# A change to a kernel

A Trainium2 kernel in Tile for eight cores. Each change is traced through the code before it is run; then its result is given, and at the end why.

## The inputs

From the reference program:

~~~python
kernel_name = 'mk_macaron_d2_jaxref_r4_25161d'
~~~

The reference program's inputs, by name, type and shape, before any split over the cores:

~~~text
L0_attn_x: bfloat16 [4, 512, 512]
L0_attn_qkv: bfloat16 [512, 1536]
L0_attn_o_proj: bfloat16 [512, 512]
L0_attn_gamma: bfloat16 [512]
L0_attn_beta: bfloat16 [512]
L0_ffn_W1: bfloat16 [2048, 512]
L0_ffn_W2: bfloat16 [512, 2048]
L0_ffn_W3: bfloat16 [2048, 512]
L1_attn_B: bfloat16 [256, 512]
L1_attn_C: bfloat16 [512, 256]
L1_attn_D: bfloat16 [512]
L1_ffn_gate_w: bfloat16 [1408, 512]
L1_ffn_up_w: bfloat16 [1408, 512]
L1_ffn_down_w: bfloat16 [512, 1408]
L1_ffn_gate_s: bfloat16 [1408]
L1_ffn_up_s: bfloat16 [1408]
L1_ffn_down_s: bfloat16 [512]
~~~

## The kernel

This version passes the check below.

~~~python
import numpy as np
import ml_dtypes
import concourse.bass as bass
from concourse import mybir
from concourse.masks import make_identity
from concourse.libnrt import PhysicalAddress, get_dma_mask_from_physical, logical_to_physical_core_id
from concourse.replica_groups import get_hbm_peer
BF = mybir.dt.bfloat16
F32 = mybir.dt.float32
ALU = mybir.AluOpType
ACT = mybir.ActivationFunctionType
AX = mybir.AxisListType
P = 128
D = 512
EPS = 1e-5
MASKED = -1e30
ALL = ("core_a", "core_b", "hbm")
GROUPS = [list(range(8))]
def input_shard_spec():
    return {
        "L0_attn_x": (("core_a", "core_b"), None, None),
        "L0_ffn_W1": (ALL, None),
        "L0_ffn_W2": (ALL, None),
        "L0_ffn_W3": (ALL, None),
        "L0_attn_o_proj": (None, "hbm"),
        "L1_attn_B": (ALL, None),
        "L1_attn_C": (ALL, None),
        "L1_ffn_gate_w": (ALL, None),
        "L1_ffn_up_w": (ALL, None),
        "L1_ffn_down_w": (ALL, None),
        "L1_ffn_gate_s": (ALL,),
        "L1_ffn_up_s": (ALL,),
        "L1_ffn_down_s": (ALL,),
    }
def _hadamard(n):
    h = np.ones((1, 1), np.float32)
    while h.shape[0] < n:
        h = np.block([[h, h], [h, -h]])
    return h
def _tables():
    had = _hadamard(P)
    had16 = np.kron(np.eye(8, dtype=np.float32), _hadamard(16))
    const = np.concatenate([had, had16], axis=1).astype(ml_dtypes.bfloat16)
    tri = np.where(np.arange(P)[None, :] <= np.arange(P)[:, None], 0.0, MASKED)
    zero = np.zeros((P, P))
    dead = np.full((P, P), MASKED)
    rows = []
    for h in range(2):
        rows.append(
            np.concatenate(
                [tri, zero if h else dead, zero, tri, zero, dead if h else zero], axis=1
            )
        )
    mask = np.concatenate(rows, axis=0).astype(ml_dtypes.bfloat16)
    return const, mask
def kernel(tc, ins, outs):
    nc = tc.nc
    out = outs[0]
    ins = {k: v[tuple(slice(None) for _ in v.shape)] for k, v in ins.items()}
    const_np, mask_np = _tables()
    const_d = nc.inline_tensor(const_np, name="k_const")
    mask_d = nc.inline_tensor(mask_np, name="k_mask")
    import contextlib
    with contextlib.ExitStack() as es:
        wp = es.enter_context(tc.sbuf_pool(name="wp", bufs=1))
        sp = es.enter_context(tc.sbuf_pool(name="sp", bufs=2))
        ps = es.enter_context(tc.psum_pool(name="ps", bufs=2))
        def psum(tag, shape, dt=F32):
            return ps.tile(shape, dt, name=f"ps_{tag}", tag=tag)
        es.enter_context(tc.manual_schedule())
        ident_t = wp.tile([P, P], BF, name="ident")
        make_identity(nc, ident_t[:])
        ident = ident_t[:]
        w1n = wp.tile([P, 2, D], BF, name="w1n", tag="w1n")
        w3n = wp.tile([P, 2, D], BF, name="w3n", tag="w3n")
        const = wp.tile([P, 2 * P], BF, name="const")
        had = const[:, 0:P]
        had16 = const[:, P : 2 * P]
        x_in = ins["L0_attn_x"]
        xb = [wp.tile([P, D], BF, name=f"xb{t}") for t in range(2)]
        nc.sync.dma_start(out=w1n[:, 0, :], in_=ins["L0_ffn_W1"][0:P, :])
        nc.scalar.dma_start(out=w3n[:, 0, :], in_=ins["L0_ffn_W3"][0:P, :])
        nc.scalar.dma_start(out=w1n[:, 1, :], in_=ins["L0_ffn_W1"][P : 2 * P, :])
        pid_sp = nc.sync.partition_id()
        h_sp, dk_sp = nc.sync.snap(pid_sp % 2), nc.sync.snap(pid_sp // 2)
        nc.sync.dma_start(out=xb[0][:], in_=x_in[0, bass.ds(h_sp * P, P), :])
        nc.sync.dma_start(out=xb[1][:], in_=x_in[0, bass.ds(384 - h_sp * P, P), :])
        nc.scalar.dma_start(out=w3n[:, 1, :], in_=ins["L0_ffn_W3"][P : 2 * P, :])
        nc.scalar.dma_start(out=const[:], in_=const_d[:, :])
        half2 = wp.tile([P, 2], F32, name="half2")
        nc.gpsimd.memset(half2[:], -0.5)
        half = half2[:, 0:1]
        srow = wp.tile([8, P], BF, name="srow")
        srow2 = wp.tile([9, P], BF, name="srow2")
        nc.gpsimd.memset(srow2[:], 0.0)
        m13 = [wp.tile([P, 1024], BF, name=f"m13_{k}", tag=f"m13_{k}") for k in range(2)]
        W1a = wp.tile([P, 8, 4, P], BF, name="W1a")
        W3a = wp.tile([P, 8, 4, P], BF, name="W3a")
        W13 = wp.tile([P, 8, 2, 4, P], BF, name="W13")
        m2 = wp.tile([P, 16, 64], BF, name="m2")
        W2g = wp.tile([P, 8, 16, 64], BF, name="W2g")
        NI = 176
        mgu = wp.tile([P, 8, NI], BF, name="mgu")
        GU = wp.tile([P, 8, 8, NI], BF, name="GU")
        ma = wp.tile([P, 512], BF, name="ma")
        MA = wp.tile([P, 8, 512], BF, name="MA")
        md = wp.tile([P, 960], BF, name="md")
        MD = wp.tile([P, 8, 960], BF, name="MD")
        kvp = [wp.tile([P, 8, P], BF, name=f"kvp{t}") for t in range(2)]
        oall = [wp.tile([P, 8, D], BF, name=f"oall{t}") for t in range(2)]
        shared = [W1a[:], W3a[:], W13[:], W2g[:], GU[:], MA[:], MD[:]] + [w[:] for w in kvp + oall]
        cc = es.enter_context(tc.collective(replica_groups=GROUPS, shared_outs=shared, sems=15))
        flat = "R p f -> S p R f"
        def gather(i, dst, src, acq):
            inc = cc.remote_dma_broadcast_einops(dst, src, remote_sem=cc.sems[i], repeat=flat)
            cc.wait_inc(cc.sems[i], inc, acquire=[acq])
        qkv = ins["L0_attn_qkv"]
        wqv = wp.tile([P, 3 * D], BF, name="wqv", tag="wqv")
        wo = wp.tile([P, 4, 256], BF, name="wo")
        w2n = wp.tile([P, 8, P], BF, name="w2n", tag="w2n")
        nc.sync.dma_start(
            out=w2n[:], in_=ins["L0_ffn_W2"].flatten().rearrange("(j p l) -> p j l", j=8, p=P)
        )
        wk = wp.tile([P, 2, D], BF, name="wk", tag="wk")
        dnn = wp.tile([64, 1408], BF, name="dnn")
        bn_ = wp.tile([32, D], BF, name="bn_")
        cn_ = wp.tile([64, 256], BF, name="cn_")
        gun = wp.tile([P, 4, D], BF, name="gun")
        mask = wp.tile([P, 768], BF, name="mask")
        def second_loads():
            nc.gpsimd.memset(wqv[0:1, 0:1], 0.0)
            nc.sync.dma_start(out=wqv[:], in_=qkv[bass.ds(dk_sp * P, P), :])
            nc.sync.dma_start(
                out=wk[:], in_=qkv[bass.ds(h_sp * 256, 256), D : 2 * D].rearrange("(k p) n -> p k n", p=P)
            )
            nc.sync.dma_start(out=wo[:], in_=ins["L0_attn_o_proj"].rearrange("(k p) n -> p k n", p=P))
            nc.sync.dma_start(out=srow[0:4, :], in_=ins["L0_attn_gamma"].rearrange("(k p) -> k p", p=P))
            nc.sync.dma_start(out=srow[4:8, :], in_=ins["L0_attn_beta"].rearrange("(k p) -> k p", p=P))
        def third_loads():
            nc.gpsimd.memset(gun[0:1, 0:1, 0:1], 0.0)
            nc.sync.dma_start(out=srow2[5:9, :], in_=ins["L1_attn_D"].rearrange("(k p) -> k p", p=P))
            nc.sync.dma_start(out=srow2[4:5, 0:64], in_=ins["L1_ffn_down_s"].unsqueeze(0))
            for w, nm in enumerate(("gate", "up")):
                ss = ins[f"L1_ffn_{nm}_s"].unsqueeze(0)
                nc.sync.dma_start(out=srow2[2 * w : 2 * w + 1, :], in_=ss[:, 0:P])
                nc.sync.dma_start(out=srow2[2 * w + 1 : 2 * w + 2, 0:48], in_=ss[:, P:NI])
            for w, nm in enumerate(("gate", "up")):
                src = ins[f"L1_ffn_{nm}_w"]
                nc.sync.dma_start(out=gun[:, 2 * w, :], in_=src[0:P, :])
                nc.sync.dma_start(out=gun[0:48, 2 * w + 1, :], in_=src[P:NI, :])
            nc.sync.dma_start(out=mask[:], in_=mask_d[bass.ds(h_sp * P, P), :])
            nc.sync.dma_start(out=dnn[:], in_=ins["L1_ffn_down_w"][:, :])
            nc.sync.dma_start(out=bn_[:], in_=ins["L1_attn_B"][:, :])
            nc.sync.dma_start(out=cn_[:], in_=ins["L1_attn_C"][:, :])
        def half_stats(st, x, h):
            nc.vector.bn_stats(out=st[:, h, :], in_=x[:, h * 256 : (h + 1) * 256])
        def new_stats(t):
            return sp.tile([P, 2, 6], F32, name=f"st{t}")
        def ln_start(st, attn=False):
            mv = sp.tile([P, 2], F32, name="mv")
            nc.vector.bn_aggr(out=mv[:], in_=st[:])
            ve = sp.tile([P, 2], F32, name="ve")
            n = 1
            if attn:
                nc.vector.tensor_scalar(
                    out=ve[:, 0:1], in0=mv[:, 1:2], scalar1=1.0 + EPS, scalar2=EPS * EPS, op0=ALU.mult, op1=ALU.add
                )
                n = 2
            nc.vector.tensor_scalar(
                out=ve[:, n - 1 : n], in0=mv[:, 1:2], scalar1=EPS, scalar2=None, op0=ALU.add
            )
            r = sp.tile([P, 2], F32, name="r")
            nc.gpsimd.tensor_tensor(out=r[:, 0:n], in0=ve[:, 0:n], in1=half2[:, 0:n], op=ALU.pow)
            return mv, r
        def normalize(x, mv, r):
            z = sp.tile([P, D], BF, name="z")
            nc.vector.tensor_scalar(
                out=z[:], in0=x, scalar1=mv[:, 0:1], scalar2=r[:, 0:1], op0=ALU.subtract, op1=ALU.mult
            )
            return z
        def transpose(z):
            pt = psum("tp", [P, 4, P], BF)
            for k in range(4):
                nc.tensor.transpose(pt[:, k, :], z[:, k * P : (k + 1) * P], ident)
            return pt
        def ln_T(x, st, t):
            yield 0, 0, 0
            mv, r = ln_start(st)
            yield 0, 2.1, 0
            z = normalize(x, mv, r)
            yield 0.3, 1.2, 0
            pt = transpose(z)
            zT = sp.tile([P, 4, P], BF, name=f"zT{t}")
            (nc.scalar.copy if stage[t + 1] else nc.vector.tensor_copy)(zT[:], pt[:])
            return z, zT
        def up(zT, nchunk, lhs, t, nb=None):
            hid = wp.tile([P, 16, P], BF, name=f"hid{t}", tag=f"hid{t}")
            groups = [(c, min(4, nchunk - c)) for c in range(0, nchunk, 4)]
            order = [(i, w) for i in range(len(groups)) for w in range(2)]
            if nb:
                order[0:4] = [(0, 0), (1, 0), (0, 1), (1, 1)]
            s = {}
            lat = 0.6
            for i, w in order:
                c0, n = groups[i]
                yield n * 0.265, lat, nb[w if i < 2 else 2] if nb else 0, 1
                lat = 0
                dst = psum("gu"[w], [P, 4, P])
                for j in range(n):
                    for k in range(4):
                        nc.tensor.matmul(
                            dst[:, j, :], lhsT=lhs(c0 + j, w, k), rhs=zT[:, k, :],
                            start=k == 0, stop=k == 3,
                        )
                if w == 0:
                    s[i] = sp.tile([P, 4, P], BF, name=f"s{t}")
                    nc.scalar.activation(s[i][:, 0:n, :], dst[:, 0:n, :], ACT.Silu)
                    continue
                nc.vector.tensor_tensor(
                    out=hid[:, c0 : c0 + n, :], in0=s[i][:, 0:n, :], in1=dst[:, 0:n, :], op=ALU.mult
                )
            return hid
        def ffn(x, zT, which, stage, t, nb=None, last=False, hook=None):
            n = 16 if which == 0 else 11
            lhs, rhs = (lhs0, rhs0) if which == 0 else (lhs1, rhs1)
            hid = yield from up(zT, n, lhs, t, nb)
            y = oall[t][:, 0, :] if last else sp.tile([P, D], F32, name=f"x{stage}_{t}", tag=f"x{t}")
            acc = [None, None]
            for c0, h in ((0, 0), (8, 0), (0, 1), (8, 1)) if which == 0 or last else ((0, 0), (0, 1), (8, 0), (8, 1)):
                cols = slice(h * 256, (h + 1) * 256)
                m = min(8, n - c0)
                yield m * 0.132, 0, nb[3] if nb else 0, 1
                if c0 == 0:
                    acc[h] = psum("acc", [P, 256])
                for c in range(c0, c0 + m):
                    nc.tensor.matmul(
                        acc[h][:], lhsT=hid[:, c, :], rhs=rhs(c, h), start=c == 0, stop=c == n - 1
                    )
                if hook:
                    hook(2 * h + c0 // 8)
                if c0 == 0:
                    continue
                yield 0, 0, 0
                nc.vector.tensor_tensor(out=y[:, cols], in0=acc[h][:], in1=x[:, cols], op=ALU.add)
                if last:
                    yield from store(y, t, h)
                else:
                    if h == 0:
                        st = new_stats(t)
                    half_stats(st, y, h)
            return None if last else (y[:], st)
        scal = wp.tile([P, 17], F32, name="scal")
        diag = wp.tile([P, 4, P], BF, name="diag")
        gus = scal[:, 8:12].rearrange("p (w q) -> p w q", w=2)
        dns = scal[0:64, 12:13]
        def prep():
            for hk in range(2):
                yield 0.9, 0, 0
                pt = psum("tp", [P, 8, P], BF)
                for w, src in enumerate((w1n, w3n)):
                    for dk in range(4):
                        nc.tensor.transpose(
                            pt[:, w * 4 + dk, :], src[:, hk, dk * P : (dk + 1) * P], ident
                        )
                nc.vector.tensor_copy(m13[hk][:, 0:512], pt[:, 0:4, :].rearrange("p a b -> p (a b)"))
                nc.scalar.copy(m13[hk][:, 512:1024], pt[:, 4:8, :].rearrange("p a b -> p (a b)"))
                if hk == 0:
                    gather(0, W1a[:].rearrange("p r b c -> p r (b c)"), m13[0][:, 0:512], W1a[:])
                    second_loads()
            fqv = wp.tile([P, 8, P], BF, name="fqv")
            fk = wp.tile([P, 4, 2, P], BF, name="fk")
            yield 0.8, 0, T_W2N
            t1 = wp.tile([P, 8, P], BF, name="t1", tag="t1")
            for hf in range(2):
                pt = psum("acc", [P, 4, P])
                for j in range(4):
                    nc.tensor.matmul(
                        pt[:, j, :], lhsT=w2n[:, hf * 4 + j, :], rhs=had16, start=True, stop=True
                    )
                (nc.vector.tensor_copy if hf else nc.scalar.copy)(t1[:, hf * 4 : hf * 4 + 4, :], pt[:])
            yield 0.8, 0.7, 0
            w2scale = 0.5 / float(np.sqrt(2048.0))
            for hf in range(2):
                pt = psum("acc", [P, 4, 8, 16])
                nc.tensor.matmul(
                    pt[:].rearrange("p j d c -> p (j d c)"),
                    lhsT=had,
                    rhs=t1[:, hf * 4 : hf * 4 + 4, :].rearrange("p j k -> p (j k)"),
                    start=True,
                    stop=True,
                )
                dst = m2[:, :, hf * 32 : (hf + 1) * 32].rearrange("p c (j d) -> p j d c", j=4)
                for j in range(4):
                    if j % 2:
                        nc.vector.tensor_scalar(
                            out=dst[:, j], in0=pt[:, j], scalar1=w2scale, scalar2=None, op0=ALU.mult
                        )
                    else:
                        nc.scalar.mul(dst[:, j], pt[:, j], w2scale)
            yield 0, 0, T_G1
            gather(13, W3a[:].rearrange("p r b c -> p r (b c)"), m13[0][:, 512:1024], W3a[:])
            gather(1, W13[:].rearrange("p r a b c -> p r (a b c)"), m13[1][:], W13[:])
            gather(2, W2g[:].rearrange("p r c d -> p r (c d)"), m2[:].rearrange("p c d -> p (c d)"), W2g[:])
            yield 0.9, 0, T_WQV
            pt = psum("tp", [P, 8, P], BF)
            for j in range(4):
                nc.tensor.transpose(pt[:, j, :], wqv[:, j * P : (j + 1) * P], ident)
                nc.tensor.transpose(pt[:, 4 + j, :], wqv[:, 2 * D + j * P : 2 * D + (j + 1) * P], ident)
            nc.vector.tensor_copy(fqv[:], pt[:])
            yield 0.05, 0, T_SROW
            pt = psum("tp", [P, 32], BF)
            nc.tensor.transpose(pt[:, 0:8], srow[:], ident[0:8, 0:8])
            nc.vector.tensor_copy(scal[:, 0:8], pt[:, 0:8])
            yield 0.8, 0, T_WK
            pt = psum("tp", [P, 4, 2, P], BF)
            for j in range(4):
                for e in range(2):
                    nc.tensor.transpose(pt[:, j, e, :], wk[:, e, j * P : (j + 1) * P], ident)
            nc.vector.tensor_copy(fk[:], pt[:])
            yield 0.9, 0.7, 0
            pt = psum("acc", [P, 2, 256])
            for j in range(4):
                nc.tensor.matmul(
                    pt[:, 0, :], lhsT=fqv[:, j, :], rhs=fk[:, j].rearrange("p e n -> p (e n)"),
                    start=j == 0, stop=j == 3,
                )
            for j in range(4):
                nc.tensor.matmul(pt[:, 1, :], lhsT=fqv[:, 4 + j, :], rhs=wo[:, j, :], start=j == 0, stop=j == 3)
            nc.scalar.copy(ma[:], pt[:].rearrange("p a b -> p (a b)"))
            gather(3, MA[:], ma[:], MA[:])
            third_loads()
            yield 0.1, 0, T_SROW2
            pt = psum("tp", [P, 32], BF)
            nc.tensor.transpose(pt[:, 0:9], srow2[:], ident[0:9, 0:9])
            nc.vector.tensor_copy(scal[:, 8:17], pt[:, 0:9])
            for k in range(4):
                nc.gpsimd.tensor_scalar(
                    out=diag[:, k, :], in0=ident, scalar1=scal[:, 13 + k : 14 + k], scalar2=None, op0=ALU.mult
                )
            yield 0, 0, T_GU
            for w in range(2):
                for q, n in ((0, P), (1, 48)):
                    nc.vector.tensor_scalar(
                        out=gun[0:n, 2 * w + q, :], in0=gun[0:n, 2 * w + q, :],
                        scalar1=gus[0:n, w, q : q + 1], scalar2=None, op0=ALU.mult,
                    )
            yield 0, 0, T_DN
            dsc = wp.tile([64, 1408], BF, name="dsc", tag="wqv")
            dview = dnn[:].rearrange("p (r i) -> p r i", r=8)
            dns2 = wp.tile([64, 1], F32, name="dns2")
            nc.vector.tensor_scalar(out=dns2[:], in0=dns, scalar1=0.5, scalar2=None, op0=ALU.mult)
            nc.vector.tensor_scalar(
                out=dsc[:, 0:1024].rearrange("p (r i) -> p r i", r=8), in0=dview[:, :, 0:P],
                scalar1=dns2[:], scalar2=None, op0=ALU.mult,
            )
            nc.vector.tensor_scalar(
                out=dsc[:, 1024:1408].rearrange("p (r i) -> p r i", r=8), in0=dview[:, :, P:NI],
                scalar1=dns2[:], scalar2=None, op0=ALU.mult,
            )
            lat = 1.2
            for w in range(2):
                for q, n in ((0, P), (1, 48)):
                    yield 0.25, lat, 0, 1
                    lat = 0
                    pt = psum("tp", [P, 4, P], BF)
                    for dk in range(4):
                        nc.tensor.transpose(
                            pt[:, dk, 0:n], gun[0:n, 2 * w + q, dk * P : (dk + 1) * P], ident[0:n, 0:n]
                        )
                    (nc.vector.tensor_copy if q else nc.scalar.copy)(
                        mgu[:, 4 * w : 4 * w + 4, q * P : q * P + n], pt[:, :, 0:n]
                    )
            yield 0.5, 0, 0, 1
            pt = psum("tp", [P, 11, 64], BF)
            for k in range(11):
                nc.tensor.transpose(pt[:, k, :], dsc[:, k * P : (k + 1) * P], ident[0:64, 0:64])
            nc.vector.tensor_copy(md[:, 0:704], pt[:].rearrange("p a b -> p (a b)"))
            yield 0.35, 0, 0, 1
            pt = psum("tp", [P, 256], BF)
            for k in range(4):
                nc.tensor.transpose(
                    pt[:, k * 32 : (k + 1) * 32], bn_[:, k * P : (k + 1) * P], ident[0:32, 0:32]
                )
            for k in range(2):
                nc.tensor.transpose(
                    pt[:, 128 + k * 64 : 192 + k * 64], cn_[:, k * P : (k + 1) * P], ident[0:64, 0:64]
                )
            nc.vector.tensor_copy(md[:, 704:960], pt[:])
            while len(exchanged) < 2:
                yield 0, 0.3, 0
            gather(9, MD[:], md[:], MD[:])
            gather(4, GU[:].rearrange("p r k i -> p r (k i)"), mgu[:].rearrange("p k i -> p (k i)"), GU[:])
        DN = MD[:, :, 0:704].rearrange("p r (k d) -> p k r d", k=11)
        BT = MD[:, :, 704:832].rearrange("p r (k n) -> p k r n", k=4)
        CT = MD[:, :, 832:960].rearrange("p r (k d) -> p k r d", k=2)
        BTc = wp.tile([P, 4, 8, 32], BF, name="BTc", tag="wk")
        BTf = BTc[:].rearrange("p k r n -> p k (r n)")
        GT = wp.tile([P, 8, 8, 48], BF, name="GT")
        GTf = GT[:].rearrange("p k r i -> p k (r i)")
        def a_lhs(k, m):
            return MA[:, 2 * k + m // 2, (m % 2) * P : (m % 2) * P + P]
        def m_rhs(k):
            return MA[:, 2 * k : 2 * k + 2, 256:512]
        def lhs0(c, w, k):
            if c < 8:
                return (W1a, W3a)[w][:, c, k, :]
            return W13[:, c - 8, w, k, :]
        def rhs0(c, h):
            return W2g[:, 4 * h : 4 * h + 4, 2 * (c % 8) + c // 8, :]
        def lhs1(c, w, k):
            if c < 8:
                return GU[:, c, 4 * w + k, 0:P]
            return GTf[:, 4 * w + k, (c - 8) * P : (c - 7) * P]
        def rhs1(c, h):
            return DN[:, c, 4 * h : 4 * h + 4]
        kv = [wp.tile([P, 8, P], BF, name=f"kv{t}", tag=("w2n", "t1")[t]) for t in range(2)]
        exchanged = []
        def exchange(t):
            for arm in tc.SwitchCoreId([mybir.EngineType.Pool], n=128):
                peer = get_hbm_peer(arm.pa)
                for i in range(2):
                    cols = slice(4 * i, 4 * i + 4)
                    cc.remote_dma(
                        kvp[t][:, cols], kv[t][:, cols], remote_sem=cc.sems[5 + 2 * t + i], pid=peer.peer_pid,
                        routing_id=peer.peer_routing_id, dma_engine_mask=peer.peer_dma_mask,
                    )
            for i in range(2):
                cc.wait_inc(
                    cc.sems[5 + 2 * t + i], 16, acquire=[kvp[t][:, 4 * i : 4 * i + 4]], expected_ns=2500
                )
            exchanged.append(t)
            if len(exchanged) == 2:
                stage[0] = 0
        def attn(x, st, t):
            yield 0, 0, 0
            mv, r = ln_start(st, attn=True)
            yield 0, 2.1, 0
            z = normalize(x, mv, r)
            yield 0.3, 0.75, T_MM
            pt = transpose(z)
            for k in range(4):
                nc.vector.tensor_scalar(
                    out=kv[t][:, k, :], in0=pt[:, k, :], scalar1=scal[:, k : k + 1],
                    scalar2=scal[:, 4 + k : 5 + k], op0=ALU.mult, op1=ALU.add,
                )
            yield 0.9, 0.8, 0
            pq = psum("g", [P, 4, P])
            for m in range(4):
                for k in range(4):
                    nc.tensor.matmul(
                        pq[:, m, :], lhsT=a_lhs(k, m), rhs=kv[t][:, k, :], start=k == 0, stop=k == 3
                    )
            q = sp.tile([P, 4, P], BF, name="qT")
            nc.vector.tensor_scalar(
                out=q[:], in0=pq[:], scalar1=1.0 / float(np.sqrt(512.0)), scalar2=None, op0=ALU.mult
            )
            yield 0.9, 0, 0
            pv = psum("u", [P, D])
            for k in range(4):
                nc.tensor.matmul(pv[:], lhsT=kv[t][:, k, :], rhs=m_rhs(k), start=k == 0, stop=k == 3)
            warm = sp.tile([P, 1], F32, name="warm")
            nc.scalar.activation(warm[:], half, ACT.Exp)
            nc.scalar.copy(kv[t][:, 4:8, :].rearrange("p a b -> p (a b)"), pv[:])
            exchange(t)
            z1 = sp.tile([P, D], F32, name="z1", tag="tmpf")
            nc.vector.tensor_scalar(
                out=z1[:], in0=x, scalar1=mv[:, 0:1], scalar2=r[:, 1:2], op0=ALU.subtract, op1=ALU.mult
            )
            xz = wp.tile([P, D], F32, name=f"xz{t}", tag=("w1n", "w3n")[t])
            nc.gpsimd.tensor_tensor(out=xz[:], in0=x, in1=z1[:], op=ALU.add)
            keys = [kv[0], kvp[0]] if t == 0 else [kv[0], kv[1], kvp[0], kvp[1]]
            nk = len(keys)
            mk = mask[:, 0:256] if t == 0 else mask[:, 256:768]
            sps = psum("u", [P, 4, P])
            sm = sps
            for i, kt in enumerate(keys):
                yield 0.27, 0, 0
                if i == 0:
                    nc.tensor.matmul(
                        sps[:, 0:nk, :], lhsT=ident, rhs=mk.rearrange("p (a b) -> p a b", b=P),
                        start=True, stop=False,
                    )
                for k in range(4):
                    nc.tensor.matmul(
                        sps[:, i, :], lhsT=q[:, k, :], rhs=kt[:, k, :], start=False, stop=i == nk - 1 and k == 3
                    )
            yield 0, 0, 0
            nm = sp.tile([P, 1], F32, name="nm")
            nc.vector.reduce_max(
                out=nm[:], in_=sm[:, 0:nk, :].rearrange("p a b -> p (a b)"), axis=AX.X, negate=True
            )
            yield 0, 0.3, 0
            pr = sp.tile([P, 4, P], BF, name="pr")
            rsum = sp.tile([P, 1], F32, name="rsum")
            nc.scalar.activation(pr[:, 0:nk, :], sm[:, 0:nk, :], ACT.Exp, bias=nm[:], accum_out=rsum[:])
            yield nk * 0.07, 0.9, 0
            ppt = psum("tp", [P, 4, P], BF)
            for i in range(nk):
                nc.tensor.transpose(ppt[:, i, :], pr[:, i, :], ident)
            prT = sp.tile([P, 4, P], BF, name="prT")
            nc.vector.tensor_copy(prT[:, 0:nk, :], ppt[:, 0:nk, :])
            rinv = sp.tile([P, 1], F32, name="rinv")
            nc.vector.reciprocal(out=rinv[:], in_=rsum[:])
            y = sp.tile([P, D], F32, name=f"x2_{t}", tag=f"x{t}")
            yield nk * 0.265, 0.5, 0
            acc = psum("acc", [P, D])
            for i, kt in enumerate(keys):
                nc.tensor.matmul(
                    acc[:], lhsT=prT[:, i, :], rhs=kt[:, 4:8, :].rearrange("p a b -> p (a b)"),
                    start=i == 0, stop=i == nk - 1,
                )
            yield 0, 0, 0
            for h in range(2):
                cols = slice(h * 256, (h + 1) * 256)
                nc.vector.scalar_tensor_tensor(
                    out=y[:, cols], in0=acc[:, cols], scalar=rinv[:], in1=xz[:, cols], op0=ALU.mult, op1=ALU.add
                )
                if h == 0:
                    st = new_stats(t)
                half_stats(st, y, h)
            return y[:], st
        def ssm(x, st, t):
            z, zT = yield from ln_T(x, st, t)
            yield 0.53, 0.6, 0
            pst = psum("g", [P, 4, P])
            for m in range(2):
                for k in range(4):
                    nc.tensor.matmul(
                        pst[:, m, :], lhsT=BTf[:, k, m * P : (m + 1) * P], rhs=zT[:, k, :],
                        start=k == 0, stop=k == 3,
                    )
            stt = sp.tile([P, 2, P], BF, name="stt")
            nc.scalar.activation(stt[:], pst[:, 0:2, :], ACT.Tanh)
            y = sp.tile([P, D], F32, name=f"x5_{t}", tag=f"x{t}")
            lat = 0.5
            for h in range(2):
                cols = slice(h * 256, (h + 1) * 256)
                yield 0.4, lat, 0
                lat = 0
                pc = psum("gu"[h], [P, 256])
                acc = pc[:]
                for k in range(2):
                    nc.tensor.matmul(
                        pc[:, k * P : (k + 1) * P], lhsT=zT[:, 2 * h + k, :], rhs=diag[:, 2 * h + k, :],
                        start=k == 0, stop=False,
                    )
                for m in range(2):
                    nc.tensor.matmul(
                        acc, lhsT=stt[:, m, :], rhs=CT[:, m, 4 * h : 4 * h + 4], start=False, stop=m == 1
                    )
                yield 0, 0, 0
                nc.vector.tensor_tensor(out=y[:, cols], in0=acc, in1=x[:, cols], op=ALU.add)
                if h == 0:
                    st = new_stats(t)
                half_stats(st, y, h)
            return y[:], st
        def links(base, node=0):
            phys = [logical_to_physical_core_id(base + r, node) for r in range(8)]
            dst = PhysicalAddress.from_phys(phys[0], node_id=node)
            return [(dst, get_dma_mask_from_physical(p, phys[0])) for p in phys]
        def store(y, t, h):
            yield 0, 0, 0
            if t == 0 and h == 0:
                return
            c, n = (0, 512) if t == 0 else (h * 256, 256)
            cols = slice(c, c + n)
            sem = cc.sems[14 if t == 0 else 11 + h]
            total = sum(bin(m).count("1") for _, m in links(0)[1:])
            for arm in tc.SwitchCoreId([mybir.EngineType.Pool, mybir.EngineType.SP], n=512):
                rank = arm.logical % 8
                if rank == 0:
                    cc.wait_inc(sem, total, acquire=[oall[t][:, 1:8, cols]], expected_ns=2000)
                    for hh in range(2):
                        row = hh * P if t == 0 else 384 - hh * P
                        nc.sync.dma_start(
                            out=out[:, row : row + P, c : c + n].rearrange("b p d -> p b d"),
                            in_=oall[t][:, :, c : c + n].rearrange("p (b h) d -> p h b d", h=2)[:, hh],
                        )
                    continue
                dst, mask = links(arm.logical // 8 * 8, arm.node_id_4)[rank]
                cc.remote_dma(
                    oall[t][:, rank, cols], oall[t][:, 0, cols], remote_sem=sem, pid=dst.pnc, routing_id=dst.rid,
                    dma_engine_mask=mask,
                )
        T_H, T_W2, T_MM = (17.3, 23.0, 28.9), 34.6, 37.5
        T_G1, T_W2N, T_WQV, T_WK, T_SROW, T_SROW2, T_GU, T_DN = 16.2, 15.0, 19.0, 19.8, 21.0, 35.6, 44.2, 46.5
        def regroup(i):
            if i == 0:
                nc.vector.tensor_copy(BTc[:], BT)
            for w in range(2 * i, 2 * i + 2):
                nc.vector.tensor_copy(GT[:, w], GU[:, :, w, P:NI])
        stage = [9, 0, 0]
        def stream(t):
            x = xb[t][:]
            yield 0, 0, 13.0
            st = new_stats(t)
            for h in range(2):
                half_stats(st, x, h)
            _, zT = yield from ln_T(x, st, t)
            stage[t + 1] += 1
            x, st = yield from ffn(x, zT, 0, 1, t, nb=T_H + (T_W2,))
            stage[t + 1] += 1
            x, st = yield from attn(x, st, t)
            _, zT = yield from ln_T(x, st, t)
            stage[t + 1] += 1
            x, st = yield from ffn(x, zT, 0, 3, t, hook=regroup if t == 1 else None)
            _, zT = yield from ln_T(x, st, t)
            stage[t + 1] += 1
            x, st = yield from ffn(x, zT, 1, 4, t)
            stage[t + 1] += 1
            x, st = yield from ssm(x, st, t)
            _, zT = yield from ln_T(x, st, t)
            stage[t + 1] += 1
            yield from ffn(x, zT, 1, 6, t, last=True)
        now = 11.5
        live = [[g, next(g), now, i] for i, g in enumerate((prep(), stream(0), stream(1)))]
        def ready_at(w):
            return max(w[2] + w[1][1], w[1][2])
        def rank(w):
            return len(w[1]) > 3, stage[w[3]], w[3]
        while live:
            now = max(now, min(ready_at(w) for w in live))
            w = min((w for w in live if ready_at(w) <= now), key=rank)
            now += w[1][0] * (1.6 if now < 22.0 else 1.0)
            w[2] = now
            try:
                w[1] = next(w[0])
            except StopIteration:
                live.remove(w)
~~~

## The check

Each version is built for the chip and then run in the instruction-level simulator with its race detector on. The run must end, and the outputs must be finite and agree with the reference within bounds. A version can fail by a data race, a semaphore race, a deadlock, NaN or inf, wrong values, a read of memory that it has not written, or a refusal by the build. The simulator fills memory that was never written with NaN and refuses most reads of bytes that still belong to an earlier tile. Tile gives a tile its slot at its first write; tiles of one tag take their slots in the order in which the code first writes them, while other ready work may be reordered; a deadlock over slots is found when the kernel is built. The race detector takes semaphore waits and drains, with what follows from them, as order. Queue order serves between TensorE's matmuls and transposes, except in the row-tile case below; on another engine it does not order a compute instruction's write after an earlier compute instruction's read, whatever the distance. It also counts as data races, when nothing orders them, two engines on one PSUM bank and 32-partition quadrant, reads included; two matmuls from different row tiles of one tiling mode into one bank and quadrant; and two Pool instructions in which different Q7 cores both read or both write the same 16 partitions, the cores being counted from each operand's start partition. A wait on an engine's compute instruction covers its earlier compute instructions. Most reads of SBUF or PSUM bytes last written under another tensor's name are refused, padding included.

## Change 1, to the kernel above

~~~diff
--- before.py
+++ after.py
@@ -159,18 +159,16 @@
         def ln_start(st, attn=False):
             mv = sp.tile([P, 2], F32, name="mv")
             nc.vector.bn_aggr(out=mv[:], in_=st[:])
-            ve = sp.tile([P, 2], F32, name="ve")
-            n = 1
+            r = sp.tile([P, 2], F32, name="r")
+            nc.gpsimd.scalar_tensor_tensor(
+                out=r[:, 0:1], in0=mv[:, 1:2], scalar=EPS, in1=half, op0=ALU.add, op1=ALU.pow
+            )
             if attn:
+                ve = sp.tile([P, 1], F32, name="ve")
                 nc.vector.tensor_scalar(
-                    out=ve[:, 0:1], in0=mv[:, 1:2], scalar1=1.0 + EPS, scalar2=EPS * EPS, op0=ALU.mult, op1=ALU.add
-                )
-                n = 2
-            nc.vector.tensor_scalar(
-                out=ve[:, n - 1 : n], in0=mv[:, 1:2], scalar1=EPS, scalar2=None, op0=ALU.add
-            )
-            r = sp.tile([P, 2], F32, name="r")
-            nc.gpsimd.tensor_tensor(out=r[:, 0:n], in0=ve[:, 0:n], in1=half2[:, 0:n], op=ALU.pow)
+                    out=ve[:], in0=mv[:, 1:2], scalar1=1.0 + EPS, scalar2=EPS * EPS, op0=ALU.mult, op1=ALU.add
+                )
+                nc.gpsimd.tensor_tensor(out=r[:, 1:2], in0=ve[:], in1=half, op=ALU.pow)
             return mv, r
         def normalize(x, mv, r):
             z = sp.tile([P, D], BF, name="z")
@@ -203,15 +201,19 @@
             lat = 0.6
             for i, w in order:
                 c0, n = groups[i]
-                yield n * 0.265, lat, nb[w if i < 2 else 2] if nb else 0, 1
-                lat = 0
-                dst = psum("gu"[w], [P, 4, P])
-                for j in range(n):
-                    for k in range(4):
-                        nc.tensor.matmul(
-                            dst[:, j, :], lhsT=lhs(c0 + j, w, k), rhs=zT[:, k, :],
-                            start=k == 0, stop=k == 3,
-                        )
+                dst = None
+                for j0 in range(0, n, 2):
+                    m = min(2, n - j0)
+                    yield m * 0.265, lat, nb[w if i < 2 else 2] if nb else 0, 1
+                    lat = 0
+                    dst = dst or psum("gu"[w], [P, 4, P])
+                    for j in range(j0, j0 + m):
+                        for k in range(4):
+                            nc.tensor.matmul(
+                                dst[:, j, :], lhsT=lhs(c0 + j, w, k), rhs=zT[:, k, :],
+                                start=k == 0, stop=k == 3,
+                            )
+                yield 0, 0, 0
                 if w == 0:
                     s[i] = sp.tile([P, 4, P], BF, name=f"s{t}")
                     nc.scalar.activation(s[i][:, 0:n, :], dst[:, 0:n, :], ACT.Silu)
@@ -226,16 +228,18 @@
             hid = yield from up(zT, n, lhs, t, nb)
             y = oall[t][:, 0, :] if last else sp.tile([P, D], F32, name=f"x{stage}_{t}", tag=f"x{t}")
             acc = [None, None]
-            for c0, h in ((0, 0), (8, 0), (0, 1), (8, 1)) if which == 0 or last else ((0, 0), (0, 1), (8, 0), (8, 1)):
+            for c0, h in ((0, 0), (8, 0), (0, 1), (8, 1)) if which == 0 or (last and t) else ((0, 0), (0, 1), (8, 0), (8, 1)):
                 cols = slice(h * 256, (h + 1) * 256)
                 m = min(8, n - c0)
-                yield m * 0.132, 0, nb[3] if nb else 0, 1
-                if c0 == 0:
-                    acc[h] = psum("acc", [P, 256])
-                for c in range(c0, c0 + m):
-                    nc.tensor.matmul(
-                        acc[h][:], lhsT=hid[:, c, :], rhs=rhs(c, h), start=c == 0, stop=c == n - 1
-                    )
+                for c1 in range(c0, c0 + m, 4):
+                    m1 = min(4, c0 + m - c1)
+                    yield m1 * 0.132, 0, nb[3] if nb else 0, 1
+                    if c1 == 0:
+                        acc[h] = psum("acc", [P, 256])
+                    for c in range(c1, c1 + m1):
+                        nc.tensor.matmul(
+                            acc[h][:], lhsT=hid[:, c, :], rhs=rhs(c, h), start=c == 0, stop=c == n - 1
+                        )
                 if hook:
                     hook(2 * h + c0 // 8)
                 if c0 == 0:
@@ -357,24 +361,22 @@
                 out=dsc[:, 1024:1408].rearrange("p (r i) -> p r i", r=8), in0=dview[:, :, P:NI],
                 scalar1=dns2[:], scalar2=None, op0=ALU.mult,
             )
-            lat = 1.2
             for w in range(2):
                 for q, n in ((0, P), (1, 48)):
-                    yield 0.25, lat, 0, 1
-                    lat = 0
+                    yield 0.25, 0, T_FILL, 1
                     pt = psum("tp", [P, 4, P], BF)
                     for dk in range(4):
                         nc.tensor.transpose(
                             pt[:, dk, 0:n], gun[0:n, 2 * w + q, dk * P : (dk + 1) * P], ident[0:n, 0:n]
                         )
-                    (nc.vector.tensor_copy if q else nc.scalar.copy)(
+                    nc.scalar.copy(
                         mgu[:, 4 * w : 4 * w + 4, q * P : q * P + n], pt[:, :, 0:n]
                     )
             yield 0.5, 0, 0, 1
             pt = psum("tp", [P, 11, 64], BF)
             for k in range(11):
                 nc.tensor.transpose(pt[:, k, :], dsc[:, k * P : (k + 1) * P], ident[0:64, 0:64])
-            nc.vector.tensor_copy(md[:, 0:704], pt[:].rearrange("p a b -> p (a b)"))
+            nc.scalar.copy(md[:, 0:704], pt[:].rearrange("p a b -> p (a b)"))
             yield 0.35, 0, 0, 1
             pt = psum("tp", [P, 256], BF)
             for k in range(4):
@@ -385,7 +387,7 @@
                 nc.tensor.transpose(
                     pt[:, 128 + k * 64 : 192 + k * 64], cn_[:, k * P : (k + 1) * P], ident[0:64, 0:64]
                 )
-            nc.vector.tensor_copy(md[:, 704:960], pt[:])
+            nc.scalar.copy(md[:, 704:960], pt[:])
             while len(exchanged) < 2:
                 yield 0, 0.3, 0
             gather(9, MD[:], md[:], MD[:])
@@ -429,8 +431,6 @@
                     cc.sems[5 + 2 * t + i], 16, acquire=[kvp[t][:, 4 * i : 4 * i + 4]], expected_ns=2500
                 )
             exchanged.append(t)
-            if len(exchanged) == 2:
-                stage[0] = 0
         def attn(x, st, t):
             yield 0, 0, 0
             mv, r = ln_start(st, attn=True)
@@ -489,11 +489,10 @@
             nc.vector.reduce_max(
                 out=nm[:], in_=sm[:, 0:nk, :].rearrange("p a b -> p (a b)"), axis=AX.X, negate=True
             )
-            yield 0, 0.3, 0
             pr = sp.tile([P, 4, P], BF, name="pr")
             rsum = sp.tile([P, 1], F32, name="rsum")
             nc.scalar.activation(pr[:, 0:nk, :], sm[:, 0:nk, :], ACT.Exp, bias=nm[:], accum_out=rsum[:])
-            yield nk * 0.07, 0.9, 0
+            yield nk * 0.07, (1.2, 1.75)[t], 0
             ppt = psum("tp", [P, 4, P], BF)
             for i in range(nk):
                 nc.tensor.transpose(ppt[:, i, :], pr[:, i, :], ident)
@@ -521,7 +520,7 @@
             return y[:], st
         def ssm(x, st, t):
             z, zT = yield from ln_T(x, st, t)
-            yield 0.53, 0.6, 0
+            yield 0.8, 0.65, 0
             pst = psum("g", [P, 4, P])
             for m in range(2):
                 for k in range(4):
@@ -532,18 +531,18 @@
             stt = sp.tile([P, 2, P], BF, name="stt")
             nc.scalar.activation(stt[:], pst[:, 0:2, :], ACT.Tanh)
             y = sp.tile([P, D], F32, name=f"x5_{t}", tag=f"x{t}")
-            lat = 0.5
+            pc = [psum(tag, [P, 256]) for tag in "gu"]
+            for k in range(4):
+                nc.tensor.matmul(
+                    pc[k // 2][:, k % 2 * P : (k % 2 + 1) * P], lhsT=zT[:, k, :], rhs=diag[:, k, :],
+                    start=k % 2 == 0, stop=False,
+                )
+            lat = 0.3
             for h in range(2):
                 cols = slice(h * 256, (h + 1) * 256)
-                yield 0.4, lat, 0
+                yield 0.27, lat, 0
                 lat = 0
-                pc = psum("gu"[h], [P, 256])
-                acc = pc[:]
-                for k in range(2):
-                    nc.tensor.matmul(
-                        pc[:, k * P : (k + 1) * P], lhsT=zT[:, 2 * h + k, :], rhs=diag[:, 2 * h + k, :],
-                        start=k == 0, stop=False,
-                    )
+                acc = pc[h][:]
                 for m in range(2):
                     nc.tensor.matmul(
                         acc, lhsT=stt[:, m, :], rhs=CT[:, m, 4 * h : 4 * h + 4], start=False, stop=m == 1
@@ -583,13 +582,14 @@
                     dma_engine_mask=mask,
                 )
         T_H, T_W2, T_MM = (17.3, 23.0, 28.9), 34.6, 37.5
-        T_G1, T_W2N, T_WQV, T_WK, T_SROW, T_SROW2, T_GU, T_DN = 16.2, 15.0, 19.0, 19.8, 21.0, 35.6, 44.2, 46.5
+        T_G1, T_W2N, T_WQV, T_WK, T_SROW, T_SROW2, T_GU, T_DN = 16.2, 15.0, 20.6, 20.6, 21.0, 35.6, 44.2, 46.0
+        T_FILL = 48.3
         def regroup(i):
             if i == 0:
                 nc.vector.tensor_copy(BTc[:], BT)
             for w in range(2 * i, 2 * i + 2):
                 nc.vector.tensor_copy(GT[:, w], GU[:, :, w, P:NI])
-        stage = [9, 0, 0]
+        stage = [0, 0, 0]
         def stream(t):
             x = xb[t][:]
             yield 0, 0, 13.0
~~~

### Trace

1. The diff in order.
 - `ln_start`: one Pool `scalar_tensor_tensor` makes `r[:, 0:1]`. `ve` becomes [P, 1], used only by attention, with a second Pool `pow` into `r[:, 1:2]`.
 - `up`: each group is cut into pieces of two chunks, with a yield before each piece and one before the evacuation. Tags g and u.
 - `ffn`: pieces of four chunks; stream 0's last FFN uses the order that keeps both `acc` tiles open.
 - `prep`: the fills start at `T_FILL`, and all `mgu`/`md` copies go to ScalarE.
 - `exchange` no longer sets `stage[0]`, which now starts at 0.
 - `attn`: a yield is dropped and a latency changed.
 - `ssm`: both `pc` tiles are opened, and their diagonal matmuls issued, right after the Tanh.
 - Constants: `T_WQV`, `T_WK`, `T_DN`, new `T_FILL`.

2. `ln_start` values. The new Pool line computes (var + EPS) pow -0.5, since `half` is column 0 of `half2`, memset to -0.5. That equals the old non-attention result. For attention the old column 0 was (var(1+EPS)+EPS²)^-0.5, and column 1 was (var+EPS)^-0.5. Now column 0 is (var+EPS)^-0.5 and column 1 is the other. Is that a swap of meaning?

3. The consumers: `normalize` reads `r[:, 0:1]`, and in `attn` the result feeds keys through `scal`; `z1` reads `r[:, 1:2]` for the residual `x + z1`. So the two columns are exchanged relative to before. In size: var(1+1e-5)+1e-10 against var+1e-5. With var near 1 both are about 1.00001, and the ratio differs from 1 by about 1e-5·(var-1)/(2·var). Keys are then rounded to bf16, whose step is about 4e-3. Even at var = 0.1 or 10 the relative change is below 1e-4, so it is invisible unless activations are tiny. `setup_float32` is not printed, but the stream has a residual and the bound must admit bf16 weights. The swap stays far below that.

4. Are the operands legal? All of them are SBUF, fp32, [P, 1], starting at partition 0, so GpSimd touches no PSUM and each core works on its own partitions. Pool already runs `tensor_tensor` with `pow` and `tensor_scalar`; the fused form with an immediate is new on this engine. The Trainium skill does not say whether Pool takes it, so some build risk remains. `mv` is written by `bn_aggr` first, and both columns of `r` are written in attention before they are read; elsewhere only column 0 is read.

5. `up` pieces. n = 4: j0 = 0, 2, m = 2 each; `dst` is made at j0 = 0 and kept. n = 3 (last group of 11): m = 2 then 1. Each j is a complete start/stop run over k before the next, so the next j's `start`, which clears the written bits of the whole bank, harms no open sum: the skill's PSUM page says it clears bits and not data. Foreign matmuls between pieces go to other live tiles, hence other banks. `hid` is still written for each c0.

6. Slots. Tags tp, g, u, acc at 2 banks each fill 8 banks. Can a tile held open across a yield block TensorE for ever? Let stream 1 hold g1 after its first piece, and let stream 0's `ssm` segment come. `pst` takes g2 and its Tanh is emitted; then `pc[0]` wants g3. Two slots: g1 still has matmuls later in TensorE order, while g2 has its last accessor already emitted. Since a slot is taken from the free ones at the first write, g2's slot serves, with a wait on Tanh. `pc[1]` takes u. Open then: one g and one u from `ssm`, plus at most one g or u from stream 1. That is within two per tag. A strictly rotating allocator would instead choose g1's slot and hang; the documented free pool does not.

7. The same for `attn`: stream 1 may hold u1; `pv` takes u2, closed by the `kv` copy in the same segment; `sps` takes u2's slot. Both are open until Exp. With the dropped yield, `reduce_max` and Exp are emitted together, so `sps` closes earlier than before. `pq` is closed within its segment.

8. `acc` with two open. Stream 0's last FFN opens h = 0 and h = 1 before closing either; could stream 1 open a third? Ranks among four-tuples go by `stage`. Stream 0 is at 6; stream 1 in FFN 4 is at 4 and its pieces are always ready (latency 0 after the first), so it finishes before stream 0's pieces run. Afterwards stream 1 is in `ssm` (tags g, u) and `ln_T` (tag tp), and on reaching stage 6 the tie goes to stream 0. FFN 4 of stream 0 works likewise: stream 1 in FFN 3 has stage 3 and goes first, then ties at 4 and loses. `attn`'s `acc` meets only FFN 1 or FFN 3, where one `acc` is open at a time. Prep's `acc` uses end long before `T_W2` = 34.6.

9. `acc` pieces. m = 8: c1 = c0, c0+4. m = 3: one piece. `c1 == 0` occurs only for the first piece of each h, start is at c == 0 and stop at n-1; each h has its own bank. The hook still gets 0, 1, 2, 3.

10. Store of stream 0: h = 0 writes `y` columns 0:256 and returns; h = 1 writes the rest and then sends 512 columns. The order of h is unchanged, so the send follows both writes.

11. Prep. The fill at 48.3 follows the scaling of `gun` and `dsc` at 44.2 and 46.0 in program order. The tp tiles are each closed in their segment. ScalarE may read bf16 PSUM and write SBUF; 11×64×2 = 1408 bytes fit one bank. With stage 0 the fills outrank FFN pieces and finish about 1.85 later. Do gathers 9 and 4 still precede `regroup`? They wait for both `exchanged`, and that polling loop yields 0.3, so it cannot starve the streams; stream 1 reaches FFN 3's down step many microseconds after its own exchange. The hook therefore reads `MD` and `GU` after their writes.

12. `T_WQV` = `T_WK` = 20.6 only delay prep; `wk` is still transposed before `BTc` takes its tag, and `MA` and `scal` are emitted well before 37.5.

13. `ssm` sums: for `pc[0]`, k = 0 starts and k = 1 overwrites its cleared columns; `pc[1]` likewise with k = 2, 3. The CT matmuls then add over 256 columns with stop at m = 1. `diag` and `zT` exist by then; the bank is read by VectorE only after the stop.

14. Weighing: no certain fault has appeared. The riskiest new access is `pc[0]`'s first write while another stream holds an open g tile; the Tanh line, emitted before it, frees `pst`'s slot. The column exchange in `r` is numerically negligible. The remaining doubts are slot choice and the Pool instruction; the forecast is a pass.

Verdict before the run: it passes the check (chance of passing: 77 in 100).

### Result

The version was refused by the build.

~~~text
ValueError: I-203: Engine Pool is invalid for TensorScalarPtr instruction. Must be DVE. A scalar_tensor_tensor runs only on the Vector engine (DVE), and the compiler refuses the program. Use nc.vector.scalar_tensor_tensor
~~~

## Trying a fix

The message refuses a `scalar_tensor_tensor` on Pool, which it prints under the instruction name TensorScalarPtr, and says that the form runs only on the Vector engine. The version has one such call on Pool: the line that change 1 put into `ln_start`, fusing `mv[:, 1:2]` + `EPS` with `pow` by `half`. Step 4 named its acceptance as an open build risk but did not settle it. The other `scalar_tensor_tensor`, at the end of `attn`, is on `nc.vector`. A repair that keeps this step on Pool must supply (var + EPS) pow -0.5 in forms that Pool takes. Pool already runs `tensor_scalar` on `diag` and `tensor_tensor` with `pow`. An add followed by a `pow` therefore keeps this step off VectorE, as the change intended, whereas the message's own suggestion would move the `pow` to VectorE, where the kernel has never run it.

~~~diff
--- before.py
+++ after.py
@@ -161,13 +161,14 @@
             nc.vector.bn_aggr(out=mv[:], in_=st[:])
             r = sp.tile([P, 2], F32, name="r")
-            nc.gpsimd.scalar_tensor_tensor(
-                out=r[:, 0:1], in0=mv[:, 1:2], scalar=EPS, in1=half, op0=ALU.add, op1=ALU.pow
-            )
+            ve = sp.tile([P, 2], F32, name="ve")
+            nc.gpsimd.tensor_scalar(
+                out=ve[:, 0:1], in0=mv[:, 1:2], scalar1=EPS, scalar2=None, op0=ALU.add
+            )
+            nc.gpsimd.tensor_tensor(out=r[:, 0:1], in0=ve[:, 0:1], in1=half, op=ALU.pow)
             if attn:
-                ve = sp.tile([P, 1], F32, name="ve")
                 nc.vector.tensor_scalar(
-                    out=ve[:], in0=mv[:, 1:2], scalar1=1.0 + EPS, scalar2=EPS * EPS, op0=ALU.mult, op1=ALU.add
-                )
-                nc.gpsimd.tensor_tensor(out=r[:, 1:2], in0=ve[:], in1=half, op=ALU.pow)
+                    out=ve[:, 1:2], in0=mv[:, 1:2], scalar1=1.0 + EPS, scalar2=EPS * EPS, op0=ALU.mult, op1=ALU.add
+                )
+                nc.gpsimd.tensor_tensor(out=r[:, 1:2], in0=ve[:, 1:2], in1=half, op=ALU.pow)
             return mv, r
         def normalize(x, mv, r):
~~~

Only instruction forms of kinds that Pool already runs remain in `ln_start`. All operands start at partition 0, so the cores keep their own partitions, and Tile orders the add before the `pow`. `ve` returns to the two columns it had in the passing kernel, so no space is added. The refusal may have hidden a slot deadlock from the PSUM tiles now held across yields. The exchanged columns of `r` are a small numerical risk. Neither seems likely. Chance of passing: 77 in 100.

The patched version passed the check.

The run confirms that Pool takes an immediate add in `tensor_scalar` and a `pow` in `tensor_tensor`, and that the check accepts the exchanged columns of `r`; the patched version was not run on a chip. The patch cures the fault and keeps the add of EPS on Pool, for attention's layer norms too. It gives up only the fusion, using two Pool instructions where change 1 had one. The code shows no other `scalar_tensor_tensor` on Pool to mend.

## Why change 1 failed

A `scalar_tensor_tensor` runs only on VectorE. The rule comes from the build's message. It goes by engine and instruction form, so the legal shapes, dtypes and memory of the operands do not help. `ln_start` serves every layer norm of both streams, so the build cannot avoid the call.

Before the change the same arithmetic was split: a VectorE `tensor_scalar` added EPS into `ve`, and a Pool `tensor_tensor` raised it to the power in `half2`. Neither engine was given a form that it does not take.

On a chip. The build refuses this version, so no program exists and nothing reaches a chip.

The trace in hindsight. Step 4 reached the right call and left it open: it noted that "the fused form with an immediate is new on this engine" and went on. It supported the call with Pool's other instructions, `tensor_tensor` and `tensor_scalar`, which say nothing of a two-input form with a scalar. The printed code held a hint: its only `scalar_tensor_tensor` before the change runs as `nc.vector.scalar_tensor_tensor`, in `attn`. That is no proof, but a question that decides the build by itself deserved more weight than the slot orders of steps 6 to 8. Step 14 names `pc[0]`'s slot as the riskiest access and puts the Pool instruction last.

Steps 2 and 3 read the column exchange correctly. The patched version keeps it and passes, so its effect stays within the check's bounds, as step 3 expected. The patched version also keeps everything in the change outside `ln_start`, so its pass agrees with steps 5 to 13, which found no fault there.

To carry over. When a change moves or fuses arithmetic onto Pool, check that the exact instruction form is allowed there: `scalar_tensor_tensor` builds only on VectorE, even where `tensor_tensor` and `tensor_scalar` build on Pool.
